# Last tile of the first pass: token rows gathered in SBUF for normalisation, with the ScalarE, GpSimd and SP tail reordered

A Trainium2 kernel in raw Bass, reviewed for correctness before it was run.

## The reference

~~~python
import numpy as np
import jax
import jax.numpy as jnp
def _softmax(x, axis=-1):
    return jax.nn.softmax(x, axis=axis)
def _gelu(x):
    return jax.nn.gelu(x, approximate=True)
def _silu(x):
    return jax.nn.silu(x)
def _sigmoid(x):
    return jax.nn.sigmoid(x)
def _layernorm(x, axis=-1, eps=1e-05):
    m = jnp.mean(x, axis=axis, keepdims=True)
    v = jnp.var(x, axis=axis, keepdims=True)
    return (x - m) / jnp.sqrt(v + eps)
def _scatter_add(tgt, idx, src, axis=0):
    return tgt.at[idx].add(src)
def _segment_sum(src, seg, n):
    return jax.ops.segment_sum(src, seg, n)
kernel_name = 'mk_adaln_ffn_d1_seqx_r2_6d2b80'
def setup_inputs(seed: int=0):
    np.random.seed(seed)
    _w = jnp.asarray
    def _rec_inputs():
        import jax
        import jax.numpy as jnp
        _rk = jax.random.key(seed)
        x = -1.394e-06 + 0.9999 * jax.random.normal(jax.random.fold_in(_rk, 1), (4, 1024, 1024), jnp.float32)
        _lenS = 1024 - jax.random.randint(jax.random.fold_in(_rk, 7), (4,), 0, max(1, 1024 // 4) + 1, jnp.int32)
        _lenS2 = 1024 - jax.random.randint(jax.random.fold_in(_rk, 8), (4,), 0, max(1, 1024 // 4) + 1, jnp.int32)
        cond_2048 = -0.00499425 + 1.0058 * jax.random.normal(jax.random.fold_in(_rk, 11), (4, 1024), jnp.float32)
        return (x, cond_2048)
    x, cond_2048 = _rec_inputs()
    def _L0_cond_setup():
        import jax, jax.numpy as jnp
        import numpy as np
        B, T, D = (16, 128, 1024)
        key = jax.random.key(seed)
        k0, k1, k2, k3 = jax.random.split(key, 4)
        scale = 1.0 / np.sqrt(D)
        return {'initial_state': jax.random.normal(k0, (B, D), jnp.float32), 'inputs': jax.random.normal(k1, (B, T, D), jnp.float32), 'W_ih': jax.random.normal(k2, (D, 3 * D), jnp.float32) * scale, 'W_hh': jax.random.normal(k3, (D, 3 * D), jnp.float32) * scale, 'b_ih': jnp.zeros((3 * D,), jnp.float32), 'b_hh': jnp.zeros((3 * D,), jnp.float32)}
    _L0_cond_all = _L0_cond_setup()
    _L0_cond_in = {k: v for k, v in _L0_cond_all.items() if k in ('W_ih', 'W_hh', 'b_ih', 'b_hh')}
    del _L0_cond_all
    def _L0_ffn_setup():
        import jax, jax.numpy as jnp
        import numpy as np
        D_MODEL = 1024
        NUM_TILES = 64
        D_SLICE = D_MODEL // NUM_TILES
        TILES_PER_CLUSTER = 8
        NUM_CLUSTERS = NUM_TILES // TILES_PER_CLUSTER
        GRID = 16
        LN_EPS = 1e-05
        DIMS = (np.arange(NUM_TILES)[:, None] * D_SLICE + np.arange(D_SLICE)[None, :]) % D_MODEL
        DIMS = jnp.asarray(DIMS, dtype=jnp.int32)
        def _forward(x, ln_gamma, ln_beta, spline_bases, spline_slopes, output_scale):
            B, S, D = x.shape
            N = B * S
            mu = jnp.mean(x, axis=-1, keepdims=True)
            var = jnp.mean(jnp.square(x - mu), axis=-1, keepdims=True)
            xn = (x - mu) * jax.lax.rsqrt(var + LN_EPS) * ln_gamma + ln_beta
            xf = xn.reshape(N, D)
            slope_sign = jnp.sign(jnp.mean(spline_slopes, axis=-1))
            tile_sigs = jnp.zeros((NUM_TILES, D), dtype=x.dtype)
            tile_sigs = tile_sigs.at[jnp.arange(NUM_TILES)[:, None], DIMS].set(slope_sign)
            cluster_sigs = jnp.sign(tile_sigs.reshape(NUM_CLUSTERS, TILES_PER_CLUSTER, D).mean(axis=1))
            cluster_assign = jnp.arange(NUM_TILES, dtype=jnp.int32) // TILES_PER_CLUSTER
            input_sigs = jnp.sign(xf)
            cluster_scores = input_sigs @ cluster_sigs.T
            best_cluster = jnp.argmax(cluster_scores, axis=-1)
            tile_scores = input_sigs @ tile_sigs.T
            in_cluster = cluster_assign[None, :] == best_cluster[:, None]
            tile_idx = jnp.argmax(jnp.where(in_cluster, tile_scores, -jnp.inf), axis=-1)
            tok_dims = DIMS[tile_idx]
            x_slice = jnp.take_along_axis(xf, tok_dims, axis=1)
            tok_min = x_slice.min(axis=1)
            tok_max = x_slice.max(axis=1)
            onehot = tile_idx[None, :] == jnp.arange(NUM_TILES)[:, None]
            tile_min = jnp.where(onehot, tok_min[None, :], jnp.inf).min(axis=1)
            tile_max = jnp.where(onehot, tok_max[None, :], -jnp.inf).max(axis=1)
            mn = tile_min[tile_idx][:, None]
            mx = tile_max[tile_idx][:, None]
            u = jnp.clip((x_slice - mn) / (mx - mn + 1e-08), 0.0, 1.0 - 1e-06)
            gi = jnp.clip((u * GRID).astype(jnp.int32), 0, GRID - 1)
            j = jnp.arange(D_SLICE)[None, :]
            b = spline_bases[tile_idx[:, None], j, gi]
            s = spline_slopes[tile_idx[:, None], j, gi]
            x_local = (u - gi.astype(u.dtype) / GRID) * GRID
            delta = (b + s * x_local) * output_scale[tile_idx][:, None]
            out = jnp.zeros_like(xf).at[jnp.arange(N)[:, None], tok_dims].set(delta)
            return x + out.reshape(B, S, D)
        key = jax.random.key(seed)
        k1, k2, k3, k4, k5, k6 = jax.random.split(key, 6)
        x = jax.random.normal(k1, (4, 2048, D_MODEL), dtype=jnp.float32)
        ln_gamma = 1.0 + 0.1 * jax.random.normal(k2, (D_MODEL,), dtype=jnp.float32)
        ln_beta = 0.1 * jax.random.normal(k3, (D_MODEL,), dtype=jnp.float32)
        spline_bases = 0.1 * jax.random.normal(k4, (NUM_TILES, D_SLICE, GRID), dtype=jnp.float32)
        spline_slopes = 0.1 + 0.1 * jax.random.normal(k5, (NUM_TILES, D_SLICE, GRID), dtype=jnp.float32)
        output_scale = 1.0 + 0.1 * jax.random.normal(k6, (NUM_TILES,), dtype=jnp.float32)
        return {'x': x, 'ln_gamma': ln_gamma, 'ln_beta': ln_beta, 'spline_bases': spline_bases, 'spline_slopes': spline_slopes, 'output_scale': output_scale}
    _L0_ffn_all = _L0_ffn_setup()
    _L0_ffn_in = {k: v for k, v in _L0_ffn_all.items() if k in ('ln_gamma', 'ln_beta', 'spline_bases', 'spline_slopes', 'output_scale')}
    del _L0_ffn_all
    return {'x': x, 'cond_2048': cond_2048, 'L0_cond_W_ih': _L0_cond_in['W_ih'], 'L0_cond_W_hh': _L0_cond_in['W_hh'], 'L0_cond_b_ih': _L0_cond_in['b_ih'], 'L0_cond_b_hh': _L0_cond_in['b_hh'], 'L0_ffn_ln_gamma': _L0_ffn_in['ln_gamma'], 'L0_ffn_ln_beta': _L0_ffn_in['ln_beta'], 'L0_ffn_spline_bases': _L0_ffn_in['spline_bases'], 'L0_ffn_spline_slopes': _L0_ffn_in['spline_slopes'], 'L0_ffn_output_scale': _L0_ffn_in['output_scale']}
def reference(x, cond_2048, L0_cond_W_ih, L0_cond_W_hh, L0_cond_b_ih, L0_cond_b_hh, L0_ffn_ln_gamma, L0_ffn_ln_beta, L0_ffn_spline_bases, L0_ffn_spline_slopes, L0_ffn_output_scale):
    import jax
    import jax.numpy as jnp
    def _L0_cond_ref(initial_state, inputs, W_ih, W_hh, b_ih, b_hh):
        import jax, jax.numpy as jnp
        import numpy as np
        B, T, D = (16, 128, 1024)
        def cell(h, x):
            gi = x @ W_ih + b_ih
            gh = h @ W_hh + b_hh
            i_r, i_z, i_n = jnp.split(gi, 3, axis=-1)
            h_r, h_z, h_n = jnp.split(gh, 3, axis=-1)
            r = jax.nn.sigmoid(i_r + h_r)
            z = jax.nn.sigmoid(i_z + h_z)
            n = jnp.tanh(i_n + r * h_n)
            h_new = (1.0 - z) * n + z * h
            return (h_new, h_new)
        xs = jnp.swapaxes(inputs, 0, 1)
        _, hs = jax.lax.scan(cell, initial_state, xs)
        return jnp.swapaxes(hs, 0, 1)
    def _L0_ffn_ref(x, ln_gamma, ln_beta, spline_bases, spline_slopes, output_scale):
        import jax, jax.numpy as jnp
        import numpy as np
        D_MODEL = 1024
        NUM_TILES = 64
        D_SLICE = D_MODEL // NUM_TILES
        TILES_PER_CLUSTER = 8
        NUM_CLUSTERS = NUM_TILES // TILES_PER_CLUSTER
        GRID = 16
        LN_EPS = 1e-05
        DIMS = (np.arange(NUM_TILES)[:, None] * D_SLICE + np.arange(D_SLICE)[None, :]) % D_MODEL
        DIMS = jnp.asarray(DIMS, dtype=jnp.int32)
        def _forward(x, ln_gamma, ln_beta, spline_bases, spline_slopes, output_scale):
            B, S, D = x.shape
            N = B * S
            mu = jnp.mean(x, axis=-1, keepdims=True)
            var = jnp.mean(jnp.square(x - mu), axis=-1, keepdims=True)
            xn = (x - mu) * jax.lax.rsqrt(var + LN_EPS) * ln_gamma + ln_beta
            xf = xn.reshape(N, D)
            slope_sign = jnp.sign(jnp.mean(spline_slopes, axis=-1))
            tile_sigs = jnp.zeros((NUM_TILES, D), dtype=x.dtype)
            tile_sigs = tile_sigs.at[jnp.arange(NUM_TILES)[:, None], DIMS].set(slope_sign)
            cluster_sigs = jnp.sign(tile_sigs.reshape(NUM_CLUSTERS, TILES_PER_CLUSTER, D).mean(axis=1))
            cluster_assign = jnp.arange(NUM_TILES, dtype=jnp.int32) // TILES_PER_CLUSTER
            input_sigs = jnp.sign(xf)
            cluster_scores = input_sigs @ cluster_sigs.T
            best_cluster = jnp.argmax(cluster_scores, axis=-1)
            tile_scores = input_sigs @ tile_sigs.T
            in_cluster = cluster_assign[None, :] == best_cluster[:, None]
            tile_idx = jnp.argmax(jnp.where(in_cluster, tile_scores, -jnp.inf), axis=-1)
            tok_dims = DIMS[tile_idx]
            x_slice = jnp.take_along_axis(xf, tok_dims, axis=1)
            tok_min = x_slice.min(axis=1)
            tok_max = x_slice.max(axis=1)
            onehot = tile_idx[None, :] == jnp.arange(NUM_TILES)[:, None]
            tile_min = jnp.where(onehot, tok_min[None, :], jnp.inf).min(axis=1)
            tile_max = jnp.where(onehot, tok_max[None, :], -jnp.inf).max(axis=1)
            mn = tile_min[tile_idx][:, None]
            mx = tile_max[tile_idx][:, None]
            u = jnp.clip((x_slice - mn) / (mx - mn + 1e-08), 0.0, 1.0 - 1e-06)
            gi = jnp.clip((u * GRID).astype(jnp.int32), 0, GRID - 1)
            j = jnp.arange(D_SLICE)[None, :]
            b = spline_bases[tile_idx[:, None], j, gi]
            s = spline_slopes[tile_idx[:, None], j, gi]
            x_local = (u - gi.astype(u.dtype) / GRID) * GRID
            delta = (b + s * x_local) * output_scale[tile_idx][:, None]
            out = jnp.zeros_like(xf).at[jnp.arange(N)[:, None], tok_dims].set(delta)
            return x + out.reshape(B, S, D)
        return _forward(x, ln_gamma, ln_beta, spline_bases, spline_slopes, output_scale)
    x = x + _L0_ffn_ref(_L0_cond_ref(cond_2048, x, L0_cond_W_ih, L0_cond_W_hh, L0_cond_b_ih, L0_cond_b_hh), L0_ffn_ln_gamma, L0_ffn_ln_beta, L0_ffn_spline_bases, L0_ffn_spline_slopes, L0_ffn_output_scale)
    return x
_drawn_inputs = setup_inputs
def setup_inputs(seed=0):
    import zlib
    import numpy as np
    out = dict(_drawn_inputs(seed))
    spreads = {'L0_cond_b_ih': (0.0, 0.1), 'L0_cond_b_hh': (0.0, 0.1)}
    factors = {'L0_ffn_ln_gamma': 5.184,
     'L0_ffn_ln_beta': 4.385,
     'L0_ffn_spline_bases': 4.708,
     'L0_ffn_spline_slopes': 8.0,
     'L0_ffn_output_scale': 8.0}
    for name, (base, spread) in spreads.items():
        noise = np.random.default_rng([zlib.crc32(name.encode()), seed]).standard_normal(out[name].shape)
        drawn = base * np.exp(spread * noise) if base else spread * noise
        out[name] = jnp.asarray(drawn.astype(out[name].dtype))
    for name, factor in factors.items():
        out[name] = (out[name] * factor).astype(out[name].dtype)
    return out
~~~

## The kernel before

This version passed the check below.

Parts that the change does not touch are left out, as marked.

~~~python
import math
import concourse.bass as bass
from concourse import mybir
from contextlib import ExitStack
F32 = mybir.dt.float32
F16 = mybir.dt.float16
BF16 = mybir.dt.bfloat16
I32 = mybir.dt.int32
ALU = mybir.AluOpType
ACT = mybir.ActivationFunctionType
AX = mybir.AxisListType
BATCH, SEQ, D = 4, 1024, 1024
P = 128
KB = D // P
CHUNKS = 16
LEN = SEQ // CHUNKS
TOKENS = BATCH * SEQ
SETS = 2
COLS = CHUNKS // SETS * BATCH
QUARTERS = P // COLS
QF = D // QUARTERS
JB = QF // COLS
QW = 3 * QF
RZ = 2 * QF
RECORD = QW + QF
POS = SETS * COLS
WARM_HEADS = 24
WARM_FULL = 20
WARM = WARM_HEADS + WARM_FULL
TILES = LEN // 2
W_SCALE, S_SCALE = 1024.0, 256.0
UNSCALE = 1.0 / (W_SCALE * S_SCALE)
SUM_SCALE = 16.0
TOLERANCE = 2.0 ** -20
DIFF_BOUND = 2.0 ** -8
DIFF_FROM = LEN - WARM_FULL
DIFF_TILE = DIFF_FROM // 2
EARLY = DIFF_TILE - 6
ENDS_TILES = ((0, EARLY), (EARLY, TILES - 2), (TILES - 2, TILES))
ENDS_STEPS = 15
ENDS_MOST = max(b - a for a, b in ENDS_TILES)
NT = 64
SLICE = D // NT
GRID = 16
PER_CLUSTER = 8
CLUSTERS = NT // PER_CLUSTER
QSLICES = QF // SLICE
BLOCK_SLICES = P // SLICE
LN_EPS = 1e-5
BIG = 1e30
NBLK = 8
BW = TOKENS // NBLK
TB = BW // P
CW = 512
CBLOCKS = 3 * D // CW
KX = 2
XPARTS = KB // KX
PIECES = CBLOCKS * XPARTS
ACCS = CBLOCKS * TB
BANKS = 8
AHEAD = 2 * XPARTS
IDLE_PRODUCTS = 40
EARLY_BLOCKS = NBLK - 1
RING = 4
LATE_STEPS = KB // SETS
# ... lines 66 to 72 left out
def input_product(nc, ctx, t, W_ih, W_hh, b_ih, b_hh, xT, gi_dram, slopes, gamma, beta, gamma_t, beta_t,
                  out_scale, sign_dram, x_rows, hs_dram, late_w):
    def sb(name, shape, dt=F32):
        return ctx.enter_context(nc.sbuf_tensor(name, shape, dt))
    def sem(name):
        return ctx.enter_context(nc.semaphore(name))
# ... lines 79 to 90 left out
    acc = [ctx.enter_context(nc.psum_tensor(f"acc{i}", [P, CW], F32)) for i in range(BANKS)]
    sign_b = t["late_ring"][:].rearrange("p r a f -> p (r a f)").bitcast(F32)[:, 0:D]
    STAGES = 6
# ... lines 94 to 119 left out
    with nc.Block() as block:
# ... lines 121 to 235 left out
        def split_x_hi(act, n, buf, k):
            act.wait_ge(x_loaded[k // KX], n * 16 + 16)
            nc.scalar.activation(x_hi[buf][:, k:k + KX], xstage[:, k:k + KX], ACT.Copy, scale=S_SCALE).then_inc(x_hi_ready, 1)
        def store_gi(act, n, e):
            cb, tb = divmod(e, TB)
# ... lines 241 to 243 left out
        def _(act):
            for k in range(KX):
                act.wait_ge(w_loaded[0] if k else first_w_loaded, 16)
                nc.scalar.activation(w_hi[:, k, 0:CW], wstage[:, 0, k], ACT.Copy, scale=W_SCALE).then_inc(w_hi_ready if k else first_hi_ready, 1)
                act.wait_ge(x_loaded[0] if k else first_x_loaded, 16)
                nc.scalar.activation(x_hi[0][:, k], xstage[:, k], ACT.Copy, scale=S_SCALE).then_inc(x_hi_ready if k else first_hi_ready, 1)
            for m in range(1, XPARTS):
                split_w_hi(act, m, m)
# ... lines 252 to 422 left out
TILE_UNIT, CLUSTER_UNIT = 64, 272
ROW_SCALE, ROW_ID, ROW_EXT, ROW = 2 * SLICE, 2 * SLICE + 1, 2 * SLICE + 2, 2 * SLICE + 4
# ... lines 425 to 430 left out
def recurrence(nc, ctx, t, h0, gi_dram, sums_dram, states_dram, hs_dram, x_rows, y_rows, tables, late_w, gamma, beta, sign_dram,
               pe_spline, dve_spline, pool_spline):
    def sb(name, shape, dt=F32):
        return ctx.enter_context(nc.sbuf_tensor(name, shape, dt))
    def sem(name):
        return ctx.enter_context(nc.semaphore(name))
# ... lines 437 to 531 left out
    TURN_FROM = DIFF_TILE - 1
    TURNED = TILES - TURN_FROM + 1
    ROUTE_STEPS = 5
    FULL, HEADS, KEPT, DIFFS, LAST, ZERO = range(6)
    def pair_of(p, i):
        return p * TILES + i + WARM // 2
    def steps_to(it, u):
        return it * 2 + (u + 1)
    def from_diffs(it):
        return it * 2 - pair_of(0, DIFF_TILE) * 2
    def nth(T):
        return T + (1 - TURN_FROM)
    Y_LATE = DIFF_TILE - 1
    def one(i):
        return slice(i, i + 1) if isinstance(i, int) else bass.ds(i, 1)
    def main_set(s):
        return 1 - s
    def whole(rows, tile):
        return rows[one(tile)].rearrange("o q p f -> (o q p) f")
    def flat(ap):
# ... lines 552 to 562 left out
    with nc.Block() as block:
# ... lines 564 to 571 left out
        def pe_step(pe, it, u, seeds, mode=FULL):
            for s in range(SETS):
                before = it * 2 + (u + seeds)
                if mode == DIFFS:
# ... lines 576 to 581 left out
                    for bank, a, b in ((rz_bank[s], 0, RZ), (n_bank[s], RZ, QW)):
                        for part in range(2):
                            nc.tensor.matmul(bank[:, 0:b - a], t["ident_sum"][:], saved_in[s][u][:, part, a:b],
                                             start=part == 0, stop=False, skip_group_check=True)
                pe.wait_ge(hi_ready[s], before)
                if mode == FULL:
                    pe_products(s, w_hi, hi, True, False)
                    pe_products(s, w_lo, hi, False, False)
                    pe.wait_ge(lo_ready[s], before)
                    pe_products(s, w_hi, lo, False, True)
                elif mode == ZERO:
# ... lines 593 to 595 left out
                yield s
        def pe_run(pe, it, u, seeds, mode=FULL, after=(None, None)):
            for s in pe_step(pe, it, u, seeds, mode):
                if after[s]:
# ... lines 600 to 620 left out
        def pe_rows(pe, T, g):
            if g == 0:
                pe.wait_ge(xhat_ready, T)
                pe.sem_inc(wait_carrier, 1)
            pe.wait_ge(half_signs, nth(T) * 2 + (g - 1))
            pe.sem_inc(wait_carrier, 1)
            for k in range(KB // 2):
                last = nc.tensor.transpose(row_bank[g][:, k * P:(k + 1) * P], xhat[:, (g * (KB // 2) + k) * P:(g * (KB // 2) + k + 1) * P],
                                           t["ident"][:])
            last.then_inc(rows_turned, 1)
        def pe_scores(pe, T):
            pe.wait_ge(half_signs, nth(T) * 2 + 2)
            pe.sem_inc(wait_carrier, 1)
            for k in range(KB):
# ... lines 635 to 646 left out
        def _(pe):
# ... lines 648 to 659 left out
            def one_pass(p, first):
# ... lines 661 to 664 left out
                with pe.Fori(0, 2) as i:
                    for u in range(2):
                        pe_run(pe, pair_of(p, i), u, seeds)
                def tile(i, ends=None, turn=True):
                    pe_run(pe, pair_of(p, i), 0, seeds, after=(ends, None))
                    pe_run(pe, pair_of(p, i), 1, seeds, after=(None, (lambda: pe_turn(pe, p * TILES + i - 1)) if turn else None))
# ... lines 671 to 690 left out
                T = p * TILES + TILES
# ... lines 692 to 709 left out
            pe_spline(pe)
        def act_step(act, it, u, s, turns, mode=FULL, after_gates=None, after_tanh=None):
            n = steps_to(it, u)
            if mode == DIFFS:
                act.wait_ge(rz_done[s], n)
                nc.scalar.activation(rz[:, s], rz_bank[s], ACT.Sigmoid, scale=UNSCALE).then_inc(rz_ready[s], 1)
                nc.scalar.activation(not_z[:, s], rz_bank[s][:, QF:RZ], ACT.Sigmoid, scale=-UNSCALE).then_inc(not_z_ready[s], 1)
            else:
                act.wait_ge(rz_sum_ready[s], n)
                nc.scalar.activation(rz[:, s], sums[:, s, 0:RZ], ACT.Sigmoid).then_inc(rz_ready[s], 1)
                nc.scalar.activation(not_z[:, s], sums[:, s, QF:RZ], ACT.Sigmoid, scale=-1.0).then_inc(not_z_ready[s], 1)
            if after_gates:
                after_gates()
# ... lines 723 to 726 left out
            if mode not in (DIFFS, LAST):
                act.wait_ge(turned[s], n + turns)
                nc.scalar.activation(hi[:, s], h_turned[:, s], ACT.Copy, scale=S_SCALE).then_inc(hi_ready[s], 1)
        def act_save(act, it, u, s):
            act.wait_ge(hn_ready[s], steps_to(it, u))
            act.wait_ge(sums_stored[s], it * 32 + (u * 16 + 16 - WARM_HEADS * 16))
            nc.scalar.activation(saved[:, s, 0], sums[:, s], ACT.Copy, scale=SUM_SCALE).then_inc(saved_hi_ready[s], 1)
        def act_keep(act, it, u, s):
            act.wait_ge(h_ready[s], steps_to(it, u))
            act.wait_ge(state_stored[s], it * 32 + (u * 16 + 32 - WARM_HEADS * 16))
            nc.scalar.activation(state_out[:, s], h[:, s, u], ACT.Copy, scale=S_SCALE).then_inc(state_out_ready[s], 1)
        def act_diff(act, it, u, s):
            act.wait_ge(hi_ready[s], steps_to(it, u) + 2)
            nc.scalar.activation(flat(lo[:, s]), flat(hi[:, s]), ACT.Square,
                                 accum_out=diff_norm2[:, s, bass.ds(from_diffs(it) + (u + 1), 1)]).then_inc(diff_seen[s], 1)
        def act_sum(act, T, unread=xhat):
            act.wait_ge(h_tok_loaded, T * 16)
            nc.scalar.activation(unread[:], h_tok[:], ACT.Copy, accum_out=row_sum[:]).then_inc(sum_ready, 1)
        def act_squares(act, T, unread=xhat):
            act.wait_ge(sum_ready, T)
            nc.scalar.activation(neg_mean[:], row_sum[:], ACT.Copy, scale=-1.0 / D).then_inc(mean_ready, 1)
            act.wait_ge(mean_ready, T)
            nc.scalar.activation(unread[:], h_tok[:], ACT.Square, bias=neg_mean[:], accum_out=square_sum[:]).then_inc(square_ready, 1)
        def act_normalise(act, T, tile):
            act.wait_ge(shift_ready, T)
            nc.scalar.activation(xhat[:], h_tok[:], ACT.Identity, bias=shift[:, one(tile)], scale=rstd[:, one(tile)])\
              .then_inc(xhat_ready, 1)
        def act_signs(act, T):
            act.wait_ge(signed_ready, T)
            nc.scalar.activation(signs[:], signed[:], ACT.Sign).then_inc(signs_ready, 1)
        def act_half_signs(act, T, g):
            if g == 0:
                act.wait_ge(tile_id_ready, T - 1)
                act.sem_inc(wait_carrier, 1)
            act.wait_ge(rows_turned, nth(T) * 2 + (g - 1))
            act.sem_inc(wait_carrier, 1)
            for k in range(KB // 2):
                at = g * (KB // 2) + k
# ... lines 765 to 773 left out
        def _(act):
# ... lines 775 to 796 left out
            def one_pass(p, first):
                turns = p + 1
                if first:
                    act.wait_ge(rows_split, 5)
                for s in range(SETS):
                    if first and s == 0:
                        continue
                    act.wait_ge(turned[s], steps_to(pair_of(p, -1), 1) + turns)
                    nc.scalar.activation(hi[:, s], h_turned[:, s], ACT.Copy, scale=S_SCALE).then_inc(hi_ready[s], 1)
                for u in range(2):
                    for s in range(SETS):
                        act_step(act, pair_of(p, 0), u, s, turns)
                def tile(i, modes, routed):
                    it, T = pair_of(p, i), p * TILES + i
                    def gates(u, s, then=None):
                        def after():
                            if modes[u * s] in (DIFFS, LAST):
                                act_diff(act, it - 1 if (u, s) == (0, 0) else it, u if s else 1 - u, 1 - s)
                            if then:
                                then()
                        return after
                    if modes[0] == DIFFS:
                        def signs_and_sum():
                            act_half_signs(act, T - 1, 1)
                            act_sum(act, T, signed)
                        act_step(act, it, 0, 0, turns, DIFFS, gates(0, 0), lambda: act_normalise(act, T - 1, i - 2))
                        act_step(act, it, 0, 1, turns, DIFFS, gates(0, 1), lambda: act_half_signs(act, T - 1, 0))
                        act_step(act, it, 1, 0, turns, DIFFS, gates(1, 0, lambda: act_hit(act, T - 2, i - 3)), signs_and_sum)
                        act_step(act, it, 1, 1, turns, DIFFS, gates(1, 1), lambda: act_squares(act, T, signed))
                        return
                    act_step(act, it, 0, 0, turns, modes[0], gates(0, 0), (lambda: act_signs(act, T - 1)) if routed else None)
                    act_step(act, it, 0, 1, turns, modes[0], gates(0, 1), lambda: act_sum(act, T))
                    act_step(act, it, 1, 0, turns, modes[1], gates(1, 0), lambda: act_squares(act, T))
                    act_step(act, it, 1, 1, turns, modes[1], gates(1, 1, (lambda: act_hit(act, T - 1, i - 2)) if routed and modes == (FULL, FULL) else None),
                             (lambda: act_normalise(act, T, i - 1)) if modes[1] == FULL else None)
                tile(1, (FULL, FULL), False)
                with act.Fori(2, DIFF_TILE - 1 if first else TILES) as i:
                    tile(i, (FULL, FULL), True)
                if first:
                    tile(DIFF_TILE - 1, (FULL, LAST), True)
                    with act.Fori(DIFF_TILE, TILES) as i:
                        tile(i, (DIFFS, DIFFS), True)
                    act_diff(act, pair_of(p, TILES - 1), 1, 1)
                T = p * TILES + TILES
                def signs_of(T):
                    if first:
                        for g in range(2):
                            act_half_signs(act, T, g)
                    else:
                        act_signs(act, T)
                if first:
                    act_normalise(act, T - 1, TILES - 2)
                    act_hit(act, T - 2, TILES - 3)
                signs_of(T - 1)
                act_sum(act, T, signed if first else xhat)
                act_squares(act, T, signed if first else xhat)
                act_normalise(act, T, TILES - 1)
                act_hit(act, T - 1, TILES - 2)
                signs_of(T)
                act_hit(act, T, TILES - 1)
            passes(act, one_pass)
        def dve_late(dve, cb, tb):
            dve.wait_ge(late_done, cb * TB + (tb + 1))
            dve.sem_inc(wait_carrier, 1)
            dve.wait_ge(late_stored[tb], cb * 16 + 16)
            dve.sem_inc(wait_carrier, 1)
            nc.vector.scalar_tensor_tensor(out=late_out[:, tb], in0=late_acc[tb], scalar=UNSCALE, in1=bias_room[:, bass.ds(cb * CW, CW)],
                                           op0=ALU.mult, op1=ALU.add).then_inc(late_free[tb], 1)
        def dve_step(dve, it, u, s, seeds, mode=FULL, after_sums=None, after_old=None):
            n = steps_to(it, u)
            h_old, h_new = h[:, s, 1 - u], h[:, s, u]
# ... lines 868 to 898 left out
            if mode not in (HEADS, KEPT):
                dve.wait_ge(h_stored[s][u], it * 16 + (16 - pair_of(0, 0) * 16))
            if mode == KEPT:
                dve.wait_ge(state_out_ready[s], it * 2 + (u + 1 - WARM_HEADS))
            nc.vector.tensor_tensor(h_new, new_n[:, s], z_old[:, s], ALU.add).then_inc(h_ready[s], 1)
            dve.wait_ge(h_ready[s], n)
            if mode in (DIFFS, LAST):
                dve.wait_ge(warm_state_loaded[s][u], from_diffs(it) * 8 + 16 * (1 + u))
# ... lines 907 to 924 left out
        def dve_signed(dve, T):
            dve.wait_ge(xhat_ready, T)
            nc.vector.tensor_tensor(signed[:], xhat[:], t["gamma_s"][:], ALU.mult).then_inc(scaled_ready, 1)
            dve.wait_ge(scaled_ready, T)
            nc.vector.tensor_tensor(signed[:], signed[:], t["beta_s"][:], ALU.add).then_inc(signed_ready, 1)
        def dve_route(dve, T, by_product=False):
            def step(ins, done):
                done[0] += 1
# ... lines 933 to 938 left out
            if by_product:
                dve.wait_ge(scores_ready, nth(T))
                done[0] += 1
                dve.sem_inc(route_step, 1)
# ... lines 943 to 954 left out
            dve.wait_ge(hit_turned, T)
            nc.vector.tensor_scalar(hit, keys[:], best[:], None, ALU.is_equal).then_inc(hit_ready, 1)
            nc.vector.scalar_tensor_tensor(out=hit_ids[:], in0=keys[:], scalar=best[:], in1=t["tile_ids"][:],
                                           op0=ALU.is_equal, op1=ALU.mult, accum_out=tile_id[:]).then_inc(tile_id_ready, 1)
        def dve_ends(dve, p, batch, part):
            a, b = ENDS_TILES[batch]
# ... lines 961 to 1002 left out
        def _(dve):
# ... lines 1004 to 1027 left out
            kept(WARM // 2 - 1, True)
            dve.wait_ge(late_inputs, (4 + QUARTERS) * 16)
            for tb in range(TB):
                dve.wait_ge(late_stored[tb], (CBLOCKS + 1) * 16)
            def begin(p, first):
                last = steps_to(pair_of(p, -1), 1)
                for s in range(SETS):
# ... lines 1035 to 1037 left out
                    else:
                        dve.wait_ge(h_stored[s][1], p * (TILES * 16) + 16)
                moved = (1,) if first else range(SETS)
                if first:
# ... lines 1042 to 1051 left out
            def one_pass(p, first):
                seeds = p + 2
                begin(p, first)
                for u in range(2):
                    for s in range(SETS):
                        dve_step(dve, pair_of(p, 0), u, s, seeds)
                def tile(i, modes, routed, ends=None):
                    it, T = pair_of(p, i), p * TILES + i
                    dve_step(dve, it, 0, 0, seeds, modes[0])
# ... lines 1061 to 1089 left out
                T = p * TILES + TILES
                last = steps_to(pair_of(p, TILES - 1), 1)
                for s in range(SETS):
                    dve.wait_ge(h_ready[s], last)
                nc.vector.tensor_copy(next_start[:, 0], h[:, 1, 1]).then_inc(start_step, 1)
                dve_route(dve, T - 1, first)
# ... lines 1096 to 1106 left out
                if first:
                    for s in range(SETS):
                        dve.wait_ge(diff_seen[s], WARM_FULL + 1)
                    nc.vector.tensor_scalar(gap_beyond[:], gap[:], TOLERANCE, None, ALU.is_gt).then_inc(first_judged, 1)
                    nc.vector.tensor_tensor(diff_both[:], diff_norm2[:, 0], diff_norm2[:, 1], ALU.add).then_inc(first_judged, 1)
                    dve.wait_ge(first_judged, 2)
# ... lines 1113 to 1116 left out
                else:
                    nc.vector.tensor_scalar(gap_over[:], gap[:], TOLERANCE, None, ALU.is_gt).then_inc(gap_ready, 1)
                dve.wait_ge(gap_summed, p + 1)
                nc.vector.tensor_copy(flag[:], gap_bank[0:1]).then_inc(pass_judged, 1)
# ... lines 1121 to 1127 left out
                for part in range(8):
                    dve_ends(dve, p, 2, part)
            passes(dve, one_pass)
            dve_spline(dve)
        def pool_scale(pool, T, tile):
            pool.wait_ge(square_ready, T)
            pool.sem_inc(wait_carrier, 1)
            nc.gpsimd.tensor_scalar(var_eps[:], square_sum[:], 1.0 / D, LN_EPS, ALU.mult, ALU.add).then_inc(var_ready, 1)
            pool.wait_ge(var_ready, T)
            nc.gpsimd.tensor_tensor(rstd[:, one(tile)], var_eps[:], t["neg_half"][:], ALU.pow).then_inc(rstd_ready, 1)
            pool.wait_ge(rstd_ready, T)
            nc.gpsimd.tensor_tensor(shift[:, one(tile)], neg_mean[:], rstd[:, one(tile)], ALU.mult).then_inc(shift_ready, 1)
        def pool_add(pool, T, tile, late=False):
            pool.wait_ge(h_tok_loaded, T * 16)
            if late:
                pool.wait_ge(late_y_begun, 16 * (TILES - Y_LATE))
            else:
                pool.wait_ge(y_begun, T * 16)
            pool.sem_inc(wait_carrier, 1)
            pool.dma_start(whole(y_rows, tile), whole(hs_dram, tile), accum_op=ALU.add, max_dma_last_dim=4096)\
              .then_inc(y_added, 16)
        def pool_keep(pool, T, tile):
            pool.wait_ge(tile_id_ready, T)
            nc.gpsimd.tensor_tensor(row_f[:], tile_id[:], t["token_row"][:, one(tile)], ALU.add).then_inc(row_known, 1)
            pool.wait_ge(row_known, T * 2 - 1)
            pool.sem_inc(wait_carrier, 1)
            nc.gpsimd.tensor_copy(row_now[:], row_f[:]).then_inc(row_known, 1)
            nc.gpsimd.tensor_copy(t["row_i"][:, one(tile)], row_f[:])
            nc.gpsimd.tensor_copy(hits[:, one(tile)].rearrange("p o t -> p (o t)"), hit).then_inc(hit_kept, 1)
            pool.wait_ge(row_known, T * 2)
            pool.wait_ge(pick_kept, T)
# ... lines 1159 to 1163 left out
        def pool_pick(pool, T, tile):
            pool.wait_ge(picked, T * 32)
            pool.sem_inc(wait_carrier, 1)
            nc.gpsimd.tensor_tensor(base[:, one(tile)].rearrange("p o j -> p (o j)"), x_now[:], pick_now[:], ALU.add)
            nc.gpsimd.tensor_copy(t["picks"][:, one(tile)].rearrange("p o j -> p (o j)"), pick_now[:]).then_inc(pick_kept, 1)
        @block.gpsimd
        def _(pool):
# ... lines 1171 to 1173 left out
            def step(ins):
                done[0] += 1
                ins.then_inc(split_step, 1)
                pool.wait_ge(split_step, done[0])
            pool.wait_ge(late_inputs, (4 + QUARTERS) * 16)
            step(split_exactly(nc.gpsimd, pool, [t["curve_parts"][:, i] for i in range(3)], curves_left, curves, step))
            split = [0]
# ... lines 1181 to 1189 left out
            def one_pass(p, first):
                def tile(i, kept):
                    T = p * TILES + i
# ... lines 1193 to 1197 left out
                        pool_pick(pool, T - 1, i - 2)
                tile(1, False)
                with pool.Fori(2, DIFF_TILE - 1 if first else TILES) as i:
                    tile(i, True)
                if first:
                    tile(DIFF_TILE - 1, False)
                    with pool.Fori(DIFF_TILE, TILES) as i:
                        pool_keep(pool, i - 2, i - 3)
                        pool_add(pool, i, i - 1, True)
                        pool_pick(pool, i - 2, i - 3)
                        pool_scale(pool, i, i - 1)
                    pool_keep(pool, TILES - 2, TILES - 3)
                    pool_pick(pool, TILES - 2, TILES - 3)
                T = p * TILES + TILES
                pool_keep(pool, T - 1, TILES - 2)
                pool_scale(pool, T, TILES - 1)
                pool_add(pool, T, TILES - 1, first)
                pool_pick(pool, T - 1, TILES - 2)
                pool_keep(pool, p * TILES + TILES, TILES - 1)
                pool_pick(pool, p * TILES + TILES, TILES - 1)
                pool.wait_ge(y_added, p * (TILES * 16) + TILES * 16)
                pool.sem_inc(wait_carrier, 1)
            passes(pool, one_pass)
            pool_spline(pool)
        def load_gi(sp, pos, s, u, of):
            load_inputs(sp, t, gi_dram, pos, s, u, of)
        def gi_used(sp, it, s, u, kept=False):
            if kept:
                sp.wait_ge(gi_kept[s], it * 32 + (u * 16 + 16 - WARM_HEADS * 16))
                sp.sem_inc(wait_carrier, 1)
            sp.wait_ge(n_sum_ready[s], steps_to(it, u))
            sp.sem_inc(wait_carrier, 1)
        def store_sums(sp, it, s, u):
# ... lines 1231 to 1248 left out
        def store_h(sp, it, tile, s, u):
            sp.wait_ge(h_ready[s], steps_to(it, u))
            sp.sem_inc(wait_carrier, 1)
            at = (u * SETS + main_set(s)) * COLS
            sp.dma_start(hs_dram[bass.ds(tile, 1), :, at:at + COLS].rearrange("o q t f -> (o q) t f"), h[:, s, u])\
              .then_inc(h_stored[s][u], 16)
        def load_h_tok(sp, T, tile):
            for s in range(SETS):
                for u in range(2):
                    sp.wait_ge(h_stored[s][u], T * 16 + 16)
                    sp.sem_inc(wait_carrier, 1)
            if not (isinstance(T, int) and T == 1):
# ... lines 1261 to 1264 left out
            sp.dma_start(h_tok[:].rearrange("p (q f) -> p q f", q=QUARTERS), hs_dram[bass.ds(tile, 1)].rearrange("o q p f -> p (o q) f"))\
              .then_inc(h_tok_loaded, 16)
        def shift_starts(sp, it, odd):
            sp.wait_ge(h_ready[odd], steps_to(it, 1))
            sp.sem_inc(wait_carrier, 1)
            for q in range(QUARTERS):
# ... lines 1271 to 1275 left out
        def _(sp):
# ... lines 1277 to 1300 left out
            heads(CBLOCKS - 1, True)
            sp.dma_start(curves, tables[:]).then_inc(late_inputs, 16)
            for f, src in enumerate((gamma.rearrange("o (k p) -> p (o k)", p=P), beta.rearrange("o (k p) -> p (o k)", p=P),
                                     sign_dram.rearrange("t j -> (t j)").rearrange("(k p) -> p k", p=P))):
                sp.dma_start(feature_cols[:, f], src, allow_slow_non_contiguous=True).then_inc(late_inputs, 16)
            for q in range(QUARTERS):
                sp.dma_start(next_start[q * COLS:q * COLS + BATCH, 1], h0[q]).then_inc(late_inputs, 16)
            for s in range(SETS):
                store_state(sp, WARM_HEADS // 2 - 1, s, 1)
# ... lines 1310 to 1316 left out
            def one_pass(p, first):
# ... lines 1318 to 1325 left out
                            store_sums(sp, WARM // 2 - 1, s, u)
                        gi_used(sp, pair_of(p, -1), s, u, first)
                        load_gi(sp, u, s, u, main_set(s))
                        if first:
                            store_state(sp, WARM // 2 - 1, s, u)
                begin_y(sp, 0)
                if first:
                    for s in range(SETS):
                        sp.wait_ge(sums_stored[s], (WARM_FULL + 1) * 16)
                        sp.wait_ge(state_stored[s], (WARM_FULL + 2) * 16)
                    for s in range(SETS):
                        load_state(sp, DIFF_FROM - 1, s, 1)
                def steps(i, before=None, after=None):
                    for u in range(2):
                        for s in range(SETS):
                            if before:
                                sp.wait_ge(n_sum_ready[s], steps_to(pair_of(p, i), u))
                                sp.sem_inc(wait_carrier, 1)
                                before(s, u)
                            if (u, s) == (0, 0) and not (isinstance(i, int) and i == 0):
                                load_h_tok(sp, p * TILES + i, i - 1)
                            store_h(sp, pair_of(p, i), i, s, u)
                            if after:
                                after(s, u)
                def next_gi(i):
                    def load(s, u):
                        load_gi(sp, i * 2 + (2 + u), s, u, main_set(s))
                    return load
                def next_diffs(i):
                    def load(s, u):
                        load_sums(sp, i * 2 + (2 + u), s, u)
                    return load
                def next_state(i):
                    def load(s, u):
                        sp.wait_ge(hi_ready[s], steps_to(pair_of(0, i), u) + 2)
                        sp.sem_inc(wait_carrier, 1)
                        load_state(sp, i * 2 + (2 + u), s, u)
                    return load
                def rows(i, late=False, then=None):
                    def after(s, u):
                        if then:
                            then(s, u)
# ... lines 1368 to 1372 left out
                if first:
                    sp.wait_ge(split_step, 5)
                steps(0, next_gi(0))
                steps(1, next_gi(1), rows(1, first))
                if first:
                    with sp.Fori(2, TILES - Y_LATE + 1) as i:
                        steps(i, next_gi(i), rows(i, True))
                with sp.Fori(TILES - Y_LATE + 1 if first else 2, DIFF_TILE - 1 if first else TILES - 1) as i:
                    steps(i, next_gi(i), rows(i))
                if first:
                    with sp.Fori(DIFF_TILE - 1, TILES - 1) as i:
                        steps(i, next_diffs(i), rows(i, then=next_state(i)))
                    steps(TILES - 1)
                    sp.sem_inc(y_begun, 16 * (TILES - Y_LATE))
                else:
                    steps(TILES - 1, None, rows(TILES - 1))
                load_h_tok(sp, p * TILES + TILES, TILES - 1)
                shift_starts(sp, pair_of(p, TILES - 1), 0)
                sp.wait_ge(y_added, p * (TILES * 16) + TILES * 16)
                sp.sem_inc(wait_carrier, 1)
            passes(sp, one_pass)
def spline(nc, ctx, t, y_slices):
    room = t["w_lo"][:].rearrange("p k n -> p (k n)")
    taken = [0]
    def sb(name, shape, dt=F32):
        halves = math.prod(shape[1:]) * (1 if dt == BF16 else 2)
        flat = room[0:shape[0], taken[0]:taken[0] + halves].bitcast(dt)
        taken[0] += (halves + 15) // 16 * 16
        dims = "abc"[:len(shape) - 1]
        return flat.rearrange(f"p ({' '.join(dims)}) -> p {' '.join(dims)}", **dict(zip(dims, shape[1:])))
    def sem(name):
        return ctx.enter_context(nc.semaphore(name))
    rows, hits_t, curve_parts, row_i, records = t["rows"], t["hits_t"], t["curve_parts"], t["row_i"], t["records"]
    HALVES = tuple(1 << k for k in reversed(range(GRID.bit_length() - 1)))
# ... lines 1407 to 1430 left out
    CELLS = ((0, 4), (4, 18), (18, TILES))
# ... lines 1432 to 1468 left out
    def dve_spline(dve):
# ... lines 1470 to 1478 left out
        split_exactly(nc.vector, dve, [row_parts[:, i] for i in range(3)], [row_left[:, i] for i in range(2)],
                      rows[:, ROW_SCALE:ROW], step).then_inc(rows_split, 1)
        def wide(ap):
            return ap.rearrange("p (i o) -> p i o", o=1).broadcast_to([P, ap.shape[1], SLICE])
# ... lines 1483 to 1526 left out
    def pool_spline(pool):
        for g, (a, b) in enumerate(GROUPS):
            pool.wait_ge(delta_ready, g + 1)
            for i in range(a, b):
                pool.indirect_dma_start(out=y_slices[:], out_offset=bass.IndirectOffsetOnAxis(ap=row_i[:, i:i + 1], axis=0),
                                        in_=delta[:, i], in_offset=None).then_inc(added, 16)
        pool.wait_ge(added, 16 * TILES)
    return pe_spline, dve_spline, pool_spline
def program(nc, xT, x_rows, h0, W_ih, W_hh, b_ih, b_hh, gamma, beta, gamma_t, beta_t, slopes, tables, out_scale, y):
    gi_dram = nc.dram_tensor("gi_scratch", [TOKENS, 3 * D], F32, kind="Internal").ap()
    sums_dram = nc.dram_tensor("sums_scratch", [WARM_FULL, SETS, P, RECORD], F32, kind="Internal").ap()
    states_dram = nc.dram_tensor("states_scratch", [WARM_FULL + 1, SETS, P, QF], F32, kind="Internal").ap()
    hs_dram = nc.dram_tensor("hs_scratch", [TILES, QUARTERS, P, QF], F32, kind="Internal").ap()
    late_w = nc.dram_tensor("late_w_scratch", [KB, P, CBLOCKS, 2, CW], F16, kind="Internal").ap()
    sign_dram = nc.dram_tensor("sign_scratch", [NT, SLICE], F32, kind="Internal").ap()
    with ExitStack() as ctx:
# ... lines 1543 to 1553 left out
        t = {n: ctx.enter_context(nc.sbuf_tensor(n, s, d)) for n, (s, d) in shapes.items()}
        t["gi"] = t["stage"][:].rearrange("p (u s f) -> p s u f", u=2, s=SETS)
        t["gi_loaded"] = [[ctx.enter_context(nc.semaphore(f"gi_loaded_{'ab'[s]}{u}")) for u in range(2)] for s in range(SETS)]
        t["late_loaded"] = [ctx.enter_context(nc.semaphore(f"late_loaded{i}")) for i in range(RING)]
        t["wait_carrier"] = ctx.enter_context(nc.semaphore("wait_carrier"))
        t["const_made"] = ctx.enter_context(nc.semaphore("const_made"))
# ... lines 1560 to 1562 left out
        t["picks"] = ctx.enter_context(nc.sbuf_tensor("picks", [P, TILES, SLICE], F32))
        t["base"] = ctx.enter_context(nc.sbuf_tensor("base", [P, TILES, SLICE], F32))
        t["banks"] = ctx.enter_context(nc.psum_tensor("banks", [P, BANKS, 512], F32))
        t["rstd"] = ctx.enter_context(nc.sbuf_tensor("rstd", [P, TILES], F32))
        t["shift"] = ctx.enter_context(nc.sbuf_tensor("shift", [P, TILES], F32))
        t["row_i"] = ctx.enter_context(nc.sbuf_tensor("row_i", [P, TILES], I32))
        t["affine_parts"] = ctx.enter_context(nc.sbuf_tensor("affine_parts", [NT, 3, 2 * SLICE], BF16))
        t["records"] = t["picks"]
        t["ends"] = ctx.enter_context(nc.sbuf_tensor("ends", [P, 2, NT], F32))
        t["hits_t"] = t["late_ring"][0:NT].rearrange("t r a f -> t (r a f)").bitcast(BF16).rearrange("t (i p) -> t i p", p=P)
        t["curve_parts"] = ctx.enter_context(nc.sbuf_tensor("curve_parts", [NT, 3, 2 * SLICE * GRID], BF16))
# ... lines 1574 to 1576 left out
def kernel(x, cond_2048, L0_cond_W_ih, L0_cond_W_hh, L0_cond_b_ih, L0_cond_b_hh, L0_ffn_ln_gamma, L0_ffn_ln_beta,
# ... lines 1578 to 1605 left out
    args = [nc.dram_tensor(f"in_{n}", a.shape, mybir.dt.from_np(a.dtype), kind="ExternalInput").ap() for n, a in arrays.items()]
    y = nc.dram_tensor("y", (TILES, QUARTERS, P, QF), F32, kind="ExternalOutput").ap()
# ... lines 1608 to 1612 left out
~~~

## The change

At the end of the first pass, the last tile's token rows should no longer travel SBUF to DRAM and back into `h_tok` before layer-norm statistics can start. SP copies each finished quarter of `h` straight into `signed`, laid out as `h_tok` would be, and then raises `h_tok_loaded` itself. ScalarE takes the sum, squares and normalisation of that tile from `signed`, using `h_tok` as the throw-away output of the sum and squares. The statistics and the GpSimd scale move ahead of the previous tile's routing work so that the tail overlaps.

~~~diff
--- before.py
+++ after.py
@@ -738,19 +738,19 @@
         def act_diff(act, it, u, s):
             act.wait_ge(hi_ready[s], steps_to(it, u) + 2)
             nc.scalar.activation(flat(lo[:, s]), flat(hi[:, s]), ACT.Square,
                                  accum_out=diff_norm2[:, s, bass.ds(from_diffs(it) + (u + 1), 1)]).then_inc(diff_seen[s], 1)
-        def act_sum(act, T, unread=xhat):
+        def act_sum(act, T, unread=xhat, rows=h_tok):
             act.wait_ge(h_tok_loaded, T * 16)
-            nc.scalar.activation(unread[:], h_tok[:], ACT.Copy, accum_out=row_sum[:]).then_inc(sum_ready, 1)
-        def act_squares(act, T, unread=xhat):
+            nc.scalar.activation(unread[:], rows[:], ACT.Copy, accum_out=row_sum[:]).then_inc(sum_ready, 1)
+        def act_squares(act, T, unread=xhat, rows=h_tok):
             act.wait_ge(sum_ready, T)
             nc.scalar.activation(neg_mean[:], row_sum[:], ACT.Copy, scale=-1.0 / D).then_inc(mean_ready, 1)
             act.wait_ge(mean_ready, T)
-            nc.scalar.activation(unread[:], h_tok[:], ACT.Square, bias=neg_mean[:], accum_out=square_sum[:]).then_inc(square_ready, 1)
-        def act_normalise(act, T, tile):
+            nc.scalar.activation(unread[:], rows[:], ACT.Square, bias=neg_mean[:], accum_out=square_sum[:]).then_inc(square_ready, 1)
+        def act_normalise(act, T, tile, rows=h_tok):
             act.wait_ge(shift_ready, T)
-            nc.scalar.activation(xhat[:], h_tok[:], ACT.Identity, bias=shift[:, one(tile)], scale=rstd[:, one(tile)])\
+            nc.scalar.activation(xhat[:], rows[:], ACT.Identity, bias=shift[:, one(tile)], scale=rstd[:, one(tile)])\
               .then_inc(xhat_ready, 1)
         def act_signs(act, T):
             act.wait_ge(signed_ready, T)
             nc.scalar.activation(signs[:], signed[:], ACT.Sign).then_inc(signs_ready, 1)
@@ -805,9 +805,9 @@
                     nc.scalar.activation(hi[:, s], h_turned[:, s], ACT.Copy, scale=S_SCALE).then_inc(hi_ready[s], 1)
                 for u in range(2):
                     for s in range(SETS):
                         act_step(act, pair_of(p, 0), u, s, turns)
-                def tile(i, modes, routed):
+                def tile(i, modes, routed, unread=signed):
                     it, T = pair_of(p, i), p * TILES + i
                     def gates(u, s, then=None):
                         def after():
                             if modes[u * s] in (DIFFS, LAST):
@@ -817,13 +817,13 @@
                         return after
                     if modes[0] == DIFFS:
                         def signs_and_sum():
                             act_half_signs(act, T - 1, 1)
-                            act_sum(act, T, signed)
+                            act_sum(act, T, unread)
                         act_step(act, it, 0, 0, turns, DIFFS, gates(0, 0), lambda: act_normalise(act, T - 1, i - 2))
                         act_step(act, it, 0, 1, turns, DIFFS, gates(0, 1), lambda: act_half_signs(act, T - 1, 0))
                         act_step(act, it, 1, 0, turns, DIFFS, gates(1, 0, lambda: act_hit(act, T - 2, i - 3)), signs_and_sum)
-                        act_step(act, it, 1, 1, turns, DIFFS, gates(1, 1), lambda: act_squares(act, T, signed))
+                        act_step(act, it, 1, 1, turns, DIFFS, gates(1, 1), lambda: act_squares(act, T, unread))
                         return
                     act_step(act, it, 0, 0, turns, modes[0], gates(0, 0), (lambda: act_signs(act, T - 1)) if routed else None)
                     act_step(act, it, 0, 1, turns, modes[0], gates(0, 1), lambda: act_sum(act, T))
                     act_step(act, it, 1, 0, turns, modes[1], gates(1, 0), lambda: act_squares(act, T))
@@ -833,10 +833,11 @@
                 with act.Fori(2, DIFF_TILE - 1 if first else TILES) as i:
                     tile(i, (FULL, FULL), True)
                 if first:
                     tile(DIFF_TILE - 1, (FULL, LAST), True)
-                    with act.Fori(DIFF_TILE, TILES) as i:
+                    with act.Fori(DIFF_TILE, TILES - 1) as i:
                         tile(i, (DIFFS, DIFFS), True)
+                    tile(TILES - 1, (DIFFS, DIFFS), True, xhat)
                     act_diff(act, pair_of(p, TILES - 1), 1, 1)
                 T = p * TILES + TILES
                 def signs_of(T):
                     if first:
@@ -845,13 +846,18 @@
                     else:
                         act_signs(act, T)
                 if first:
                     act_normalise(act, T - 1, TILES - 2)
+                    act_sum(act, T, h_tok, signed)
+                    act_squares(act, T, h_tok, signed)
                     act_hit(act, T - 2, TILES - 3)
-                signs_of(T - 1)
-                act_sum(act, T, signed if first else xhat)
-                act_squares(act, T, signed if first else xhat)
-                act_normalise(act, T, TILES - 1)
+                    signs_of(T - 1)
+                    act_normalise(act, T, TILES - 1, signed)
+                else:
+                    signs_of(T - 1)
+                    act_sum(act, T)
+                    act_squares(act, T)
+                    act_normalise(act, T, TILES - 1)
                 act_hit(act, T - 1, TILES - 2)
                 signs_of(T)
                 act_hit(act, T, TILES - 1)
             passes(act, one_pass)
@@ -1136,10 +1142,15 @@
             pool.wait_ge(var_ready, T)
             nc.gpsimd.tensor_tensor(rstd[:, one(tile)], var_eps[:], t["neg_half"][:], ALU.pow).then_inc(rstd_ready, 1)
             pool.wait_ge(rstd_ready, T)
             nc.gpsimd.tensor_tensor(shift[:, one(tile)], neg_mean[:], rstd[:, one(tile)], ALU.mult).then_inc(shift_ready, 1)
-        def pool_add(pool, T, tile, late=False):
-            pool.wait_ge(h_tok_loaded, T * 16)
+        def pool_add(pool, T, tile, late=False, of_sbuf=False):
+            if of_sbuf:
+                for s in range(SETS):
+                    for u in range(2):
+                        pool.wait_ge(h_stored[s][u], T * 16 + 16)
+            else:
+                pool.wait_ge(h_tok_loaded, T * 16)
             if late:
                 pool.wait_ge(late_y_begun, 16 * (TILES - Y_LATE))
             else:
                 pool.wait_ge(y_begun, T * 16)
@@ -1206,13 +1217,15 @@
                         pool_add(pool, i, i - 1, True)
                         pool_pick(pool, i - 2, i - 3)
                         pool_scale(pool, i, i - 1)
                     pool_keep(pool, TILES - 2, TILES - 3)
+                    pool_scale(pool, TILES, TILES - 1)
                     pool_pick(pool, TILES - 2, TILES - 3)
                 T = p * TILES + TILES
                 pool_keep(pool, T - 1, TILES - 2)
-                pool_scale(pool, T, TILES - 1)
-                pool_add(pool, T, TILES - 1, first)
+                if not first:
+                    pool_scale(pool, T, TILES - 1)
+                pool_add(pool, T, TILES - 1, first, first)
                 pool_pick(pool, T - 1, TILES - 2)
                 pool_keep(pool, p * TILES + TILES, TILES - 1)
                 pool_pick(pool, p * TILES + TILES, TILES - 1)
                 pool.wait_ge(y_added, p * (TILES * 16) + TILES * 16)
@@ -1334,17 +1347,31 @@
                         sp.wait_ge(sums_stored[s], (WARM_FULL + 1) * 16)
                         sp.wait_ge(state_stored[s], (WARM_FULL + 2) * 16)
                     for s in range(SETS):
                         load_state(sp, DIFF_FROM - 1, s, 1)
-                def steps(i, before=None, after=None):
+                def gather_rows(s, u):
+                    if (u, s) == (0, 0):
+                        sp.wait_ge(square_ready, TILES - 2)
+                        sp.sem_inc(wait_carrier, 1)
+                        sp.wait_ge(rows_turned, nth(TILES - 2) * 2)
+                        sp.sem_inc(wait_carrier, 1)
+                    sp.wait_ge(h_ready[s], steps_to(pair_of(0, TILES - 1), u))
+                    sp.sem_inc(wait_carrier, 1)
+                    at = (u * SETS + main_set(s)) * COLS
+                    for q in range(QUARTERS):
+                        sp.dma_start(signed[at:at + COLS, q * QF:(q + 1) * QF], h[q * COLS:(q + 1) * COLS, s, u])\
+                          .then_inc(late_inputs, 16)
+                def steps(i, before=None, after=None, gather=None):
                     for u in range(2):
                         for s in range(SETS):
                             if before:
                                 sp.wait_ge(n_sum_ready[s], steps_to(pair_of(p, i), u))
                                 sp.sem_inc(wait_carrier, 1)
                                 before(s, u)
                             if (u, s) == (0, 0) and not (isinstance(i, int) and i == 0):
                                 load_h_tok(sp, p * TILES + i, i - 1)
+                            if gather:
+                                gather(s, u)
                             store_h(sp, pair_of(p, i), i, s, u)
                             if after:
                                 after(s, u)
                 def next_gi(i):
@@ -1381,14 +1408,18 @@
                     steps(i, next_gi(i), rows(i))
                 if first:
                     with sp.Fori(DIFF_TILE - 1, TILES - 1) as i:
                         steps(i, next_diffs(i), rows(i, then=next_state(i)))
-                    steps(TILES - 1)
+                    steps(TILES - 1, gather=gather_rows)
                     sp.sem_inc(y_begun, 16 * (TILES - Y_LATE))
                 else:
                     steps(TILES - 1, None, rows(TILES - 1))
-                load_h_tok(sp, p * TILES + TILES, TILES - 1)
                 shift_starts(sp, pair_of(p, TILES - 1), 0)
+                if first:
+                    sp.wait_ge(late_inputs, (4 + QUARTERS) * 16 + 2 * SETS * QUARTERS * 16)
+                    sp.sem_inc(h_tok_loaded, 16)
+                else:
+                    load_h_tok(sp, p * TILES + TILES, TILES - 1)
                 sp.wait_ge(y_added, p * (TILES * 16) + TILES * 16)
                 sp.sem_inc(wait_carrier, 1)
             passes(sp, one_pass)
 def spline(nc, ctx, t, y_slices):
~~~

## The check

The check is the build for the chip, then a run in the instruction-level simulator with its race detector on. The run must end, and the outputs must be finite and agree with the reference within bounds. The ways it can end:

A. it passes
B. a data race: two accesses to the same memory (SBUF, PSUM or DRAM) that nothing orders, a PSUM bank conflict among them
C. a semaphore race: a wait that different increments can meet, or an increment or clear that is not ordered with a wait and can change what the wait sees
D. deadlock or hang: instructions wait on each other for ever, whether the build finds the cycle, the simulator stops, or the run times out
E. NaN or inf turns up in an output or on the way
F. wrong values: finite, but they differ from the reference by more than the check allows
G. a read of memory that was never written or still holds another tile's data, or an access out of bounds
H. the build refuses the kernel: no space, an operand or instruction that the hardware rules do not allow, or a check of the builder such as low-precision accumulation
I. the chip stops the program with an error

## The review, before the run

**Constants.** TILES=32, SETS=2, COLS=32, QUARTERS=4, QF=256, DIFF_TILE=22, and `nth(T)` = T−20.

**Layout.** `store_h` puts `h[q*32+t, s, u]` at `hs_dram[tile, q, at+t]`. `load_h_tok` reads that as row `at+t`, columns `q*QF…`. `gather_rows` writes `signed[at:at+COLS, q*QF:(q+1)*QF]` from `h[q*COLS:(q+1)*COLS, s, u]` with the same `at`. The 16 blocks are disjoint and cover 128×1024. SP cannot cast, so `signed` must be F32; its declaration is hidden, but F32 is the `sb` default.

**`signed`, old users.** The loop now ends at tile 30, and tile 31 sends its junk to `xhat`. The last ScalarE write to `signed` is therefore `act_squares` of T=30. SP waits for `square_ready, TILES - 2`, which is that write. ScalarE reads `signed` only after `h_tok_loaded` reaches 512.

**`xhat` as junk in tile 31.** `act_sum` follows `act_half_signs(T-1, 1)`, which waits for `rows_turned` 20. Both transposes of T=30 are finished by then. `act_normalise(31)` comes after `shift_ready` 31, behind both junk writes. Safe.

**`late_inputs`.** The old count is 8 DMAs, 128. The gather adds 4 calls × 4 DMAs × 16 = 256, and SP waits for 384. The earlier waits for 128 by VectorE and GpSimd precede the gather: `split_step` 5 covers GpSimd and `h_ready` covers VectorE.

**`h_tok_loaded`.** 31 loads give 496, and `sem_inc` makes 512. The increment must not stand in for load 31. ScalarE's `act_sum(31)` waits for 496, and its gates for step (1,1) come after that. VectorE's `h_ready[1]` needs those gates, and `gather(1,1)` waits for that `h_ready`. Load 31 is therefore complete before the `sem_inc`. GpSimd's wait for 496 may come late, but it cannot be met early.

**`h` reuse.** VectorE may enter another pass only after routing T=32. That needs the scores of T=32, hence `xhat` 32, hence `h_tok_loaded` 512, hence the finished gather. Inside tile 31 nothing overwrites that tile's `h`.

**Deadlock.**
- SP now blocks before storing tile 31 until `rows_turned` is 20. VectorE's write of `h` in tile 31 needs `h_stored` = 31·16+16, which is tile 30's stores, already issued. The sums and states for tile 31 were also issued in tile 30.
- `act_sum(32)` needs SP, the gather and tile 31's `h_ready`.
- `pool_scale(32)` sits behind `pool_keep(30)`, which needs routing of T=30. That uses half-signs already made in tile 31.
- `act_squares(32)` needs nothing from `pool_pick(30)`. No cycle appears.

**Statistics buffers.** `act_normalise(31)` waited for `shift_ready` 31, so GpSimd has finished with `neg_mean` and `square_sum` before T=32 rewrites them. `act_normalise(32)` follows `signs_of(31)`, so the transposes have left `xhat`.

**`pool_add(32)`.** It waits for all four `h_stored` at 32·16+16 = 528, the same values `load_h_tok` used before reading `hs_dram`. `late_y_begun` is unchanged.

**Later passes.** ScalarE and GpSimd keep the old order. SP only swaps `shift_starts` with the load, and its visible wait, on `h_ready`, is already satisfied there.

**Numerics.** The same F32 values go through the same instructions; only the source address differs.

**Least trust.** `act_normalise(act, T - 1, TILES - 2)` reads `h_tok`, and `act_sum(act, T, h_tok, signed)` writes it next on the same engine. No semaphore wait covers that read. ScalarE is a strict FIFO (the Trainium skill, "TensorE: Matmul & The Clock Gate"), so the read stays ahead of the later write. This is write-after-read, not the read-after-write that needs a wait. The aliases in the hidden declarations are the other unknown.

Chances: A 0.76, B 0.09, C 0.04, D 0.04, E 0.01, F 0.03, G 0.01, H 0.02, I 0.00.

Forecast: A.

## The result

The version failed with a data race.

~~~text
RaceCondition: Single-core race (core 0)
WRITE(x_keep) without proper synchronization with prior op READ(x_keep) which is Activation instruction #1451, but this WRITE is only synchronized with Activation instructions through #1449.
Prior Instruction I-13933 : ACT Activation wait:S[shift_ready]>=31 out=[dt.float32@x_keep_set+1024:[[4096, 128], [1, 1024]]] in=[dt.float32@x_keep_set:[[4096, 128], [1, 1024]], dt.float32@shift_set+30:[[32, 128], [1, 1]], dt.float32@rstd_set+30:[[32, 128], [1, 1]], 0] func=ActivationFunctionType.Identity  update:S[xhat_ready]++1
Current Instruction I-13935 : ACT Activation wait:S[h_tok_loaded]>=512 out=[dt.float32@x_keep_set:[[4096, 128], [1, 1024]], dt.float32@column_set+4:[[11, 128], [1, 1]]] in=[dt.float32@x_keep_set+2048:[[4096, 128], [1, 1024]], 0, 1, 0] func=ActivationFunctionType.Copy  update:S[sum_ready]++1
~~~

## Why

**The fault.** The tail of ScalarE's first pass now reads:

`act_normalise(act, T - 1, TILES - 2)`
`act_sum(act, T, h_tok, signed)`

Here T is `p * TILES + TILES`, which is 32 in the first pass. The first call reads `h_tok` and writes `xhat`. The second uses `h_tok` as its throw-away output and reads `signed`. Its only wait is `act.wait_ge(h_tok_loaded, T * 16)`, which is 512.

The message shows the same pair. I-13933 waits for `shift_ready` 31, reads `x_keep_set` at offset 0 and writes at +1024. I-13935 waits for `h_tok_loaded` 512, reads at +2048 and writes at offset 0. So `h_tok`, `xhat` and `signed` lie at 0, 1024 and 2048 elements of one allocation. The write covers exactly the 1024 elements that I-13933 reads.

**Why no semaphore orders them.** `act_normalise` signals its end with `xhat_ready`, and nothing between the two instructions waits for it. The wait for 512 does not carry that fact either. The last 16 come from `sp.sem_inc(h_tok_loaded, 16)`. In front of it SP waits for `late_inputs`, that is, for the gather DMAs. Those hang on `h_ready` of tile 31, on `square_ready` 30 and on `rows_turned`, all reached without `act_normalise(31)`.

The tool's "through #1449" fits this. Before the normalise, ScalarE issues the lone `act_diff`, and before that the squares of T=31. `shift_ready` 31 proves those squares done, through GpSimd's `square_ready` wait. Counted so, #1449 is the Square, #1450 the `act_diff` and #1451 the normalise. Lines 723 to 726 are left out, so this numbering is a fit, not a proof.

**What changed.** In all the printed old code ScalarE only read `h_tok`. The junk of `act_sum` and `act_squares` went to `xhat` or `signed`, and the only printed writer of `h_tok` was SP's load. The change made ScalarE a writer of `h_tok` too. It also replaced the last `load_h_tok` of the first pass by a bare increment. That load had to be ordered after the previous normalise in the version that passed. Lines 1261 to 1264, which probably hold that order, are left out.

**What is not part of it.** The gather, `pool_add` with `of_sbuf`, the moved `pool_scale` and the use of `xhat` as junk in tile 31 are not named in the message.

**Smallest repair (not run).** In the `if first:` tail, put `act.wait_ge(xhat_ready, T - 1)` before `act_sum(act, T, h_tok, signed)`. `xhat_ready` rises once per `act_normalise`, so 31 means that the normalise of T=31 has completed. That instruction is earlier on the same engine, so the wait cannot deadlock. `act_squares(32)` also writes `h_tok`, but it already waits for `sum_ready` 32, so the same wait covers it. The wait makes the order real; it does not merely hide the report.

**Not settled.** The run stopped at the first race. Whether anything later would fail, and how much time the wait costs, is not shown.

## On a chip

Probably only the checker objects: the Trainium skill's "TensorE: Matmul & The Clock Gate" calls ScalarE's queue strict FIFO, so the normalise should have read each element of `h_tok` before the next activation writes it. That is an inference; the stale same-engine accesses measured in the skill are reads after writes, and nothing shown measures a write after a read on ScalarE.

## The review in hindsight

The review found the very pair of instructions and named it as deserving the least trust. It wrote "No semaphore wait covers that read", which is the fault. It then dismissed it: "This is write-after-read, not the read-after-write that needs a wait." That sentence took an argument about the chip's queue for a rule of the race detector. Nothing printed says that the detector exempts two instructions of one engine.

Outcome B turned on whether the detector sees the two accesses as ordered, and the review had already found that no semaphore orders them. B got 0.09 and the forecast was A, so the cause was named and the wrong letter chosen.

The code gave a warning. Before the change no printed ScalarE instruction wrote `h_tok`, so the passing version was no evidence that such a write is accepted unguarded. The junk outputs of the sum and the squares had visible guards: in the full-mode tiles `act_signs` waits for `signed_ready` of the previous token tile, which proves VectorE's read of `xhat` done, before `act_sum` writes over `xhat`, and `act_normalise` of the previous token tile waits for `shift_ready`, which proves the earlier junk writes done.

The checks of the gather, the counts and the deadlock paths were not contradicted by the run.

## What to carry to other kernels

When a throw-away output is moved to another buffer, treat it as a new writer and find the wait or explicit drain that orders it after every earlier reader, readers on the same engine included. In this run the simulator's race detector reported a write after a read between two ScalarE instructions even though the queue is strict FIFO. When a DMA that signalled a semaphore is replaced by a bare `sem_inc`, list what the old signal proved to its waiters and check that the new one still proves it.
